# A change to a kernel

A Trainium2 kernel in raw Bass. Each change is traced through the code before it is run; then its result is given, and at the end why.

## The inputs

From the reference program:

~~~python
kernel_name = 'mk_seq_postln_d1_jaxref_r8_2f11e6'
_drawn_inputs = setup_inputs
def setup_inputs(seed: int=0):
    np.random.seed(seed)
    _w = jnp.asarray
    def _L0_attn_setup():
        import jax, jax.numpy as jnp
        import numpy as np
        EMBED = 128
        WIN = 128
        NUM_HEADS = 16
        HQ = 16
        HKV = 4
        HEAD_DIM = EMBED // NUM_HEADS
        G = HQ // HKV
        key = jax.random.key(seed)
        k = jax.random.split(key, 5)
        B, S = (1, 256)
        x = jax.random.normal(k[0], (B, S, EMBED), dtype=jnp.float32)
        Wq = jax.random.normal(k[1], (HQ * HEAD_DIM, EMBED), dtype=jnp.float32) * 0.02
        Wk = jax.random.normal(k[2], (HKV * HEAD_DIM, EMBED), dtype=jnp.float32) * 0.02
        Wv = jax.random.normal(k[3], (HKV * HEAD_DIM, EMBED), dtype=jnp.float32) * 0.02
        Wo = jax.random.normal(k[4], (EMBED, HQ * HEAD_DIM), dtype=jnp.float32) * 0.02
        return {'x': x, 'Wq': Wq, 'Wk': Wk, 'Wv': Wv, 'Wo': Wo}
    _L0_attn_in = _L0_attn_setup()
    def _L0_ffn_setup():
        import jax, jax.numpy as jnp
        import numpy as np
        TOP_K = 2
        key = jax.random.key(seed)
        ks = jax.random.split(key, 5)
        B, T, D, E, F = (2, 256, 128, 8, 256)
        scale_d = 1.0 / np.sqrt(D)
        scale_f = 1.0 / np.sqrt(F)
        return {'x': jax.random.normal(ks[0], (B, T, D), jnp.float32), 'kernel_router_DE': jax.random.normal(ks[1], (D, E), jnp.float32) * scale_d, 'kernel_gating_EDF': jax.random.normal(ks[2], (E, D, F), jnp.float32) * scale_d, 'kernel_up_EDF': jax.random.normal(ks[3], (E, D, F), jnp.float32) * scale_d, 'kernel_down_EFD': jax.random.normal(ks[4], (E, F, D), jnp.float32) * scale_f}
    _L0_ffn_in = _L0_ffn_setup()
    _d = {'L0_attn_x': _L0_attn_in['x'], 'L0_attn_Wq': _L0_attn_in['Wq'], 'L0_attn_Wk': _L0_attn_in['Wk'], 'L0_attn_Wv': _L0_attn_in['Wv'], 'L0_attn_Wo': _L0_attn_in['Wo'], 'L0_ffn_kernel_router_DE': _L0_ffn_in['kernel_router_DE'], 'L0_ffn_kernel_gating_EDF': _L0_ffn_in['kernel_gating_EDF'], 'L0_ffn_kernel_up_EDF': _L0_ffn_in['kernel_up_EDF'], 'L0_ffn_kernel_down_EFD': _L0_ffn_in['kernel_down_EFD']}
    _x0 = _d['L0_attn_x']
    _d['L0_attn_x'] = jax.random.normal(jax.random.fold_in(jax.random.key(seed), 1), (2, 2048, 128), dtype=_x0.dtype)
    del _x0
    return _d
def setup_inputs(seed=0):
    import zlib
    import numpy as np
    out = dict(_drawn_inputs(seed))
    spreads = {}
    factors = {'L0_attn_Wq': 8.0, 'L0_attn_Wk': 8.0, 'L0_attn_Wv': 2.886}
    for name, (base, spread) in spreads.items():
        noise = np.random.default_rng([zlib.crc32(name.encode()), seed]).standard_normal(out[name].shape)
        drawn = base * np.exp(spread * noise) if base else spread * noise
        out[name] = jnp.asarray(drawn.astype(out[name].dtype))
    for name, factor in factors.items():
        out[name] = (out[name] * factor).astype(out[name].dtype)
    return out
~~~

## The kernel

This version passes the check below. Parts that the changes do not touch are left out, as marked.

~~~python
from contextlib import ExitStack
import numpy as np
import concourse.bass as bass
from concourse import mybir
F32 = mybir.dt.float32
F32R = mybir.dt.float32r
BF16 = mybir.dt.bfloat16
I32 = mybir.dt.int32
ALU = mybir.AluOpType
ACT = mybir.ActivationFunctionType
AX = mybir.AxisListType
P = 128
D = 128
SEQ = 2048
NB = 2
TOK = NB * SEQ
NT = TOK // P
TPS = SEQ // P
KV, G, HD = 4, 4, 8
NR, NV = 2, 2
GT = 4 * P
NGR = TOK // GT
TC = G * P
E, F = 8, 256
FH = F // P
NH = E * FH
SCALE = 1.0 / float(np.sqrt(np.float32(HD)))
BIG = 1e30
EPS = 1e-5
RSQRT_SEED = 0x5F3759DF
KA, KB = 48, 50
RING = 8
RT_OPS = 20
RT_TILES = 8
SL_OPS = 8
TB_OPS = 19
TB_ROWS = 13
PARTS = [(0, 16), (16, 27), (27, 32)]
NPH = len(PARTS)
CAP = SEQ + P
NJ = SEQ // P
SLOTS = 40
BLOCKS = [2 * (b - a) + E for a, b in PARTS]
UNIT = [(ph, i) for ph in range(NPH) for i in range(BLOCKS[ph] // 2)]
EW = 5 * F
ROWS = E * CAP + E * P
NU = len(UNIT)
LAST_UNIT = [max(k for k in range(NU) if UNIT[k][0] == ph) for ph in range(NPH)]
XIN, YOUT, YIN = 6, 8, 16
SETS = [(0, 20), (20, 24), (24, 28), (28, 31), (31, 32)]
CB_TILE, CB_SET = 4, 12
def combined_before(t):
    return CB_TILE * t + CB_SET * sum(b <= t for a, b in SETS)
def set_of(t):
    return next(i for i, (a, b) in enumerate(SETS) if a <= t < b)
def part_of(t):
    return next(ph for ph, (a, b) in enumerate(PARTS) if a <= t < b)
RANKED = [(0, 8), (8, 16), (16, 24), (24, 27), (27, 32)]
def groups(ph):
    return [r for r, (a, b) in enumerate(RANKED) if a == PARTS[ph][0]][0], [r for r, (a, b) in enumerate(RANKED) if b == PARTS[ph][1]][0] + 1
C_ID = 0
C_REV = C_ID + P
C_ADD = C_REV + E
C_DREP = C_ADD + 32
C_SEL = C_DREP + 32
C_VSEL = C_SEL + 2
C_BLK = C_VSEL + 2
C_ROW = C_BLK + 16
C_LO = C_ROW + 2
C_RUN = C_LO + 2
C_J = C_RUN + E
C_LE = C_J + NJ
C_I = C_LE + E * E
C_IROW = C_I + SLOTS
C_F32_END = C_IROW + SLOTS
C_ONEQ = C_F32_END
C_AL = C_ONEQ + P
C_AR = C_AL + 32
C_ONEK = C_AR + 32
C_BL = C_ONEK + P
C_BR = C_BL + 64
C_BEFORE = C_BR + 64
C_ALL = C_BEFORE + P
C_END = C_ALL + P
M_ONEQ, M_AL, M_AR, M_ONEK, M_BL, M_BR, M_BEFORE, M_ALL, M_END = (
    c - C_ONEQ for c in (C_ONEQ, C_AL, C_AR, C_ONEK, C_BL, C_BR, C_BEFORE, C_ALL, C_END))
FIRST = -4
def first_of_batch(t):
    return t % TPS == 0
def last_of_batch(t):
    return t % TPS == TPS - 1
def a_items(t):
    return [0, 1, 2, 3] + ([] if last_of_batch(t) else [4])
def b_items(t):
    return [i for i in range(5) if not (i == 0 and first_of_batch(t)) and not (i == 3 and last_of_batch(t))]
ITEMS = []
# ... lines 97 to 101 left out
AT = {it: n for n, it in enumerate(ITEMS)}
COUNT = {}
# ... lines 104 to 106 left out
N_A = sum(it[0] == "A" for it in ITEMS)
N_B = len(ITEMS) - N_A
def b_done(t):
    return COUNT["B", t, b_items(t)[-1]]
def rounds(t):
    full = [i for i in b_items(t) if i < 4]
    halves = ([] if first_of_batch(t) else [(4, 0)]) + ([] if last_of_batch(t) else [(4, 1)])
    pieces = [(i, None) for i in full] + halves
    if len(full) == 3:
        pieces = [(full[0], None), (full[1], None), (full[2], None), halves[0]]
    return [pieces[n:n + 2] for n in range(0, len(pieces), 2)]
ROUND_AT = {}
# ... lines 119 to 121 left out
ITEM_ROUND = {}
# ... lines 123 to 126 left out
B_LIST = [it for it in ITEMS if it[0] == "B"]
def ln_group(s):
    m = (s - 5) // 4
    return m if (s - 5) % 4 == 0 and 0 <= m < NGR else None
def x_tile(s):
    t = s - 6
    return t if 0 <= t < NT else None
def lg_group(s):
    m = (s - 10) // 4
    return m if (s - 10) % 4 == 0 and 0 <= m < NGR else None
RT_AT, RANK_AT, SLOT_AT = {}, {}, {}
# ... lines 138 to 155 left out
EXP_AT = {s_: (e[0], 0) for s_, e in RT_AT.items() if e[1][0] == 0}
EXP_AT.update({s_ - (e[1][0] == 18 and e[0] == NT // RT_TILES - 1): (e[0], 1) for s_, e in RT_AT.items()
               if any(a_ <= 18 < b_ for a_, b_ in e[1:])})
def projected(s):
    for n in range(1, NGR):
        first = FIRST if n == 1 else 4 * n - 7
        for what, at in (("q", first), ("k", first + (1 if n == 1 else 2)), ("v", first + 3)):
            if s == at:
                return n, what
    return None
TAIL_END = NT + 14
SMALL, STEP_OF = {}, {}
# ... lines 168 to 176 left out
    if s_ in RANK_AT:
        SMALL["rk", RANK_AT[s_]] = len(SMALL) + 1
    for key_ in SMALL:
        STEP_OF.setdefault(key_, s_)
def k_ready(n):
    return 5 * n + 4
def attention_moe(nc, x, xT, wq, wk, wv, wo, wr, wgu, wd, consts, out, q_scr, xs, ys):
    with ExitStack() as ctx:
        def sb(name, shape, dt=F32):
            return ctx.enter_context(nc.sbuf_tensor(name, shape, dt))
        def sem(name):
            return ctx.enter_context(nc.semaphore(name))
        cst = sb("cst", [P, C_F32_END])
# ... lines 190 to 193 left out
        wq_sb = sb("wq_sb", [P, P])
        wk_sb = sb("wk_sb", [P, P])
        wv_sb = sb("wv_sb", [P, KV * HD])
        wo_sb = sb("wo_sb", [P, D])
        wr_sb = sb("wr_sb", [P, E])
        xt = sb("xt", [P, 2, 2 * GT])
        vs = sb("vs", [P, 8, 32])
        xr = sb("xr", [P, NT, D])
        qs = sb("qs", [P, GT])
        qh = sb("qh", [P, GT], F32R)
        ql = sb("ql", [P, GT], F32R)
        ks = sb("ks", [P, GT])
        kh = sb("kh", [P, GT], F32R)
# ... lines 207 to 252 left out
        pX = [ctx.enter_context(nc.psum_tensor(f"pX{i}", [P, 2, 512], F32)) for i in range(3)]
        pV = ctx.enter_context(nc.psum_tensor("pV", [P, 512], F32))
        pM = ctx.enter_context(nc.psum_tensor("pM", [P, 512], F32))
# ... lines 256 to 267 left out
        xt_in = sem("xt_in")
        m_psum = sem("m_psum")
        m_evac = sem("m_evac")
        p0_psum = sem("p0_psum")
        v0_copied = sem("v0_copied")
        k_ops = sem("k_ops")
        q_split = sem("q_split")
        v_done = sem("v_done")
        q_out = sem("q_out")
        q_in = sem("q_in")
        q_first = sem("q_first")
        a_psum = sem("a_psum")
        a_max = sem("a_max")
        nm_done = sem("nm_done")
        nm_in = sem("nm_in")
# ... lines 283 to 319 left out
        def wait(eng, s, n):
            if n > 0:
                eng.wait_ge(s, n)
        def pair(item):
            return pX[AT[item] % 3]
        def wait_pair(eng, item):
            n = AT[item] - 3
            if n >= 0:
                old = ITEMS[n]
                eng.wait_ge(a_max if old[0] == "A" else exp_done, COUNT[old])
        def tile(t):
            return xr[:, t, :]
        def rows_done(eng, ph):
            last = LAST_UNIT[ph] + 1
            for j in range(YOUT):
                wait(eng, s_ys[j], 16 * len(range(j, last, YOUT)))
        def rows_combined(eng, t):
            eng.wait_ge(cb_ops, combined_before(t) + 2)
        def write_queries(eng, n, j):
            for g in range(G):
                eng.dma_start(q_scr[n % 2][j].rearrange("a p c g t -> (a p) c g t")[:, :, g, :],
                              (qh, ql)[j][32 * g:32 * g + 32, :].bitcast(F32).rearrange("p (c t) -> p c t", t=32)
                              ).then_inc(q_out, 16)
        def read_queries(eng, n, j):
            for pr in range(NR):
                row = 64 * pr + 16 * j
                eng.dma_start(q[row:row + 16, n % 2].bitcast(F32).rearrange("p s c -> p (s c)"),
                              q_scr[n % 2][(0, 1, 0)[j], pr].rearrange("p c g t -> p (c g t)")).then_inc(q_in, 16)
        def read_first_queries(eng, j, first, last, done):
            for pr in range(NR):
                row = 64 * pr + 16 * j
                eng.dma_start(q[row:row + 16, 0, first:last].bitcast(F32).rearrange("p s c -> p (s c)"),
                              q_scr[0][(0, 1, 0)[j], pr, :, 4 * first:4 * last].rearrange("p c g t -> p (c g t)")).then_inc(done, 16)
        NORMS = 12
        TABLE_0 = {27: (0, 5), 30: (5, TB_ROWS)}
        ZEROS_AT = (19, 26)
        TABLE_AT = (13, 18)
        COMBINE_AT = []
        for t in range(NT):
            COMBINE_AT.append(max([LAST_UNIT[part_of(t)] + 5] + [n + 1 for n in COMBINE_AT[-1:]]))
        MOE_STEPS = {0: [NT], 1: [NT + 1], 4: [NT + 2, NT + 3], 5: [NT + 4, NT + 5]}
        MOE_STEPS.update({k: [NT + k] for k in range(6, 14)})
        block = ctx.enter_context(nc.Block())
        @block.sync
        def _(sp):
            xg = xT.rearrange("d (n t) -> d n t", t=2 * GT)
            sp.dma_start(xt[:, 0, :], xg[:, 0, :]).then_inc(xt_in, 16)
            sp.dma_start(wq_sb[:], wq).then_inc(s_wq, 16)
            sp.dma_start(wk_sb[:], wk).then_inc(s_wk, 16)
            sp.dma_start(cst[:], consts[:, 0:C_F32_END]).then_inc(s_cst, 16)
            sp.dma_start(wv_sb[:], wv).then_inc(s_wv, 16)
            sp.wait_ge(xt_in, 16)
            sp.dma_start(xt[:, 1, :], xg[:, 1, :]).then_inc(xt_in, 16)
            def queries_out(n):
                wait(sp, q_in, 96 * (n - 1))
                if n == 2:
                    sp.wait_ge(q_first, 96)
                for j in range(2):
                    sp.wait_ge(q_split, 2 * n + j + 1)
                    write_queries(sp, n, j)
            def queries_in(n):
                sp.wait_ge(q_out, 128 * (n + 1))
                if n >= 2:
                    sp.wait_ge(b_psum, b_done(4 * (n - 2) + 3))
                for j in range(3):
                    read_queries(sp, n, j)
            def rows_at(places, most):
                return nc.values_load_multi_w_load_instructions(
                    places, engines=[mybir.EngineType.SP], min_val=0, max_val=most,
                    skip_runtime_bounds_check_because="counts of at most 2048 tokens an expert, made on the chip")[1]
            def zeros_last(ph):
                sp.wait_ge(s_none, 1)
                sp.dma_start(xs[ph][E * CAP:, :].rearrange("(j p) c -> p j c", p=P),
                             none[:].rearrange("p (o c) -> p o c", o=1).broadcast_to([P, E, D])).then_inc(s_fill[ph], 16)
            def zeros_behind(ph, first, last):
                if first == 0:
                    sp.wait_ge(sl_ops, groups(ph)[1] * SL_OPS)
                for row in rows_at(ends[0:1, ph, first:last], E * CAP - P):
                    sp.dma_start(xs[ph][bass.ds(row, P), :], none[:]).then_inc(s_fill[ph], 16)
            def step(s):
                if 0 <= s + 1 < NT:
                    a = s + 1
                    sp.wait_ge(m_evac, SMALL["nm", a])
                    wait(sp, nm_in, 64 * a)
                    for v in range(KV):
                        row = 64 * (v // 2) + KA + v % 2
                        sp.dma_start(
                            q[row:row + 1, (a // 4) % 2, a % 4, :].bitcast(F32).rearrange("o (c t) -> o c t", c=4),
                            stage[4 * v:4 * v + 4, a % 2, :].bitcast(F32)).then_inc(nm_in, 16)
                for n in range(1, NGR):
                    if s == (FIRST + 1 if n == 1 else 4 * n - 6):
                        queries_out(n)
                    if s == 4 * n - 4:
                        queries_in(n)
                    if s == 4 * n - 4 and n + 1 < NGR:
                        sp.wait_ge(m_evac, SMALL["v", n])
                        sp.wait_ge(xt_in, 16 * (n + 1))
                        sp.dma_start(xt[:, (n + 1) % 2, :], xg[:, n + 1, :]).then_inc(xt_in, 16)
                if s % 4 == 0 and 0 <= s < NT:
                    sp.dma_start(xr[:, s:s + 4, :], x.rearrange("(t p) d -> p t d", p=P)[:, s:s + 4, :]
                                 ).then_inc(s_z[s // 4 % 2], 16)
                if s in (15, 17, 19):
                    zeros_last((s - 15) // 2)
                if s == 27:
                    zeros_behind(0, 0, E)
                if s == 13:
                    sp.dma_start(we_parts[:, :, 4 * F:].bitcast(F32), wd.rearrange("p (e c) -> p e c", e=E)).then_inc(s_wd, 16)
                if 2 <= s < 10 and s % 2 == 0:
                    c = (s - 2) // 2
                    wait(sp, s_split, 2 * c)
                    sp.dma_start(raw[:], wgu[:, c * 1024:(c + 1) * 1024]).then_inc(s_raw, 16)
            sp.wait_ge(q_split, 1)
            write_queries(sp, 0, 0)
            sp.wait_ge(q_out, 128)
            read_first_queries(sp, 0, 0, 1, q_first)
            read_first_queries(sp, 2, 0, 1, q_first)
            read_first_queries(sp, 0, 1, 4, q_in)
            read_first_queries(sp, 2, 1, 4, q_in)
            for s in range(FIRST, NT):
                step(s)
            def rows_in(k):
                ph, i = UNIT[k]
                if i == 0:
                    sp.wait_ge(tb_ops, ph * TB_OPS + TB_ROWS)
                    sp.wait_ge(s_xs[ph], 32 * (PARTS[ph][1] - PARTS[ph][0]))
                    sp.wait_ge(s_fill[ph], 16 * (E + 1))
                if k == 0:
                    sp.wait_ge(m_evac, SMALL["v", NGR - 1])
                if k >= XIN:
                    sp.wait_ge(t_psum, k - XIN + 1)
                for h, row in enumerate(rows_at(tab[0:1, ph, 0, 2 * i:2 * i + 2], ROWS - P)):
                    sp.dma_start(xin[:, k % XIN, h], xs[ph][bass.ds(row, P), :]).then_inc(s_xin[k % XIN], 16)
            def results_out(first, last):
                sp.wait_ge(n2_done, last)
                sp.dma_start(out.rearrange("(t p) d -> p t d", p=P)[:, first:last, :], xr[:, first:last, :]).then_inc(s_out, 16)
# ... lines 455 to 463 left out
            results_out(NT - 1, NT)
            sp.wait_ge(s_out, 16 * (NGR + 1))
        @block.gpsimd
        def _(pool):
# ... lines 468 to 470 left out
            def spread_keys(n, v):
                c0 = (16 * n) % (SEQ // 32)
                return pool.tensor_scalar(kx[:, c0:c0 + 16, v, :], kh[:].bitcast(F32).rearrange("p (c k) -> p c k", k=32),
                                          cst[:, C_ROW + v:C_ROW + v + 1], cst[:, C_SEL + v:C_SEL + v + 1],
                                          ALU.mult, ALU.add)
            def spread_values(n):
                if n >= 4:
                    t = min(4 * (n - 4) + 4, TPS - 1)
                    pool.wait_ge(pv_done, ROUND_AT[t, len(rounds(t)) - 1])
                c0 = (8 * n) % (SEQ // 64)
                pool.tensor_tensor(
                    vx[:, c0:c0 + 8, :, 0:16], vs[:].rearrange("p c (a e) -> p c a e", a=NR),
                    cst[:, C_BLK:C_BLK + 16].rearrange("p (c a e) -> p c a e", c=1, a=1).broadcast_to([P, 8, NR, 16]),
                    ALU.mult).then_inc(v_done, 1)
            def project(n, what):
                if what == "k":
                    done = k_ready(n - 1)
                    pool.wait_ge(m_evac, SMALL["k", n])
                    pool.wait_ge(k_ops, done)
                    pool.tensor_copy(kh[:], ks[:]).then_inc(k_ops, 1)
                    pool.wait_ge(k_ops, done + 1)
                    pool.tensor_scalar(kt[:], kh[:].bitcast(F32), cst[:, C_LO:C_LO + 1], None, ALU.mult).then_inc(k_ops, 1)
                    pool.wait_ge(k_ops, done + 2)
                    pool.tensor_tensor(kh[:], ks[:], kt[:], ALU.subtract).then_inc(k_ops, 1)
                    pool.wait_ge(k_ops, done + 3)
                    if n >= 4:
                        pool.wait_ge(b_psum, b_done(min(4 * (n - 4) + 4, TPS - 1)))
                    for v in range(NV):
                        spread_keys(n, v).then_inc(k_ops, 1)
                if what == "q":
                    pool.wait_ge(m_evac, SMALL["q", n])
                    pool.wait_ge(q_out, 128 * n)
                    pool.tensor_copy(qh[:], qs[:]).then_inc(q_split, 1)
                    pool.wait_ge(q_split, 2 * n + 1)
                    pool.tensor_tensor(ql[:], qs[:], qh[:].bitcast(F32), ALU.subtract).then_inc(q_split, 1)
                if what == "v":
                    pool.wait_ge(m_evac, SMALL["v", n])
                    spread_values(n)
            pool.wait_ge(s_cst, 16)
            pool.wait_ge(k_ops, 2)
            spread_keys(0, 1).then_inc(k_ops, 1)
            pool.wait_ge(v0_copied, 1)
            pool.wait_ge(s_zero, 2)
            spread_values(0)
            def norm(m):
                a, y, h = (nw[:, m % 2, i, :] for i in range(3))
                pool.wait_ge(ln_seed, 2 * m + 2)
                for n in range(NORMS):
                    wait(pool, ln_ops, m * NORMS + n)
                    if n % 4 == 0:
                        op = pool.tensor_tensor(h, y, y, ALU.mult)
                    elif n % 4 == 1:
                        op = pool.tensor_tensor(h, h, a, ALU.mult)
                    elif n % 4 == 2:
                        op = pool.tensor_scalar(h, h, -0.5, 1.5, ALU.mult, ALU.add)
                    else:
                        op = pool.tensor_tensor(y, y, h, ALU.mult)
                    op.then_inc(ln_ops, 1)
                pool.wait_ge(ln_ops, m * NORMS + NORMS)
                for i in range(4):
                    pool.tensor_scalar(tile(4 * m + i), tile(4 * m + i), mv[:, m % 2, i, 0:1], y[:, i:i + 1],
                                       ALU.subtract, ALU.mult).then_inc(x1_done, 1)
            def split_weights(c):
                rows = raw[:].rearrange("p (e f) -> p e f", e=2)
                hi, lo = (we_parts[:, 2 * c:2 * c + 2, i * 2 * F:(i + 1) * 2 * F] for i in range(2))
                pool.wait_ge(s_raw, 16 * c + 16)
                pool.tensor_copy(hi, rows).then_inc(s_split, 1)
                pool.wait_ge(s_split, 2 * c + 1)
                pool.tensor_tensor(lo, rows, hi.bitcast(F32), ALU.subtract).then_inc(s_split, 1)
# ... lines 540 to 549 left out
            def rows_back(t):
                ph = part_of(t)
                if t == PARTS[ph][0]:
                    pool.wait_ge(tb_ops, (ph + 1) * TB_OPS)
                    rows_done(pool, ph)
                if t >= YIN:
                    rows_combined(pool, t - YIN)
                for k in range(2):
                    pool.indirect_dma_start(yin[:, t % YIN, k, :], None, ys[ph][:, :],
                                            bass.IndirectOffsetOnAxis(ap=source[:, t, k:k + 1], axis=0),
                                            bounds_check=BLOCKS[ph] * P - 1, oob_is_err=False).then_inc(s_yin[t % YIN], 16)
            def step(s):
                if projected(s) is not None:
                    project(*projected(s))
                if s == 28:
                    for t in range(12, 16):
                        sort_rows(t)
                if ln_group(s) is not None:
                    norm(ln_group(s))
                if 3 <= s < 11 and s % 2 == 1:
                    split_weights((s - 3) // 2)
                if 20 <= s < 28:
                    sort_rows(s - 20)
                if s == 27:
                    for t in range(8, 12):
                        sort_rows(t)
# ... lines 576 to 588 left out
        def _(pe):
            def q_cols(t, rows, pr, a, b):
                return q[64 * pr:64 * pr + rows, (t // 4) % 2, t % 4, a * P:b * P]
            def k_cols(rows, pr, a, b):
                return kx[64 * pr:64 * pr + rows, a:b].rearrange("p c v k -> p (c v k)")
            def mask_rows(pr, a, b):
                return mask[64 * pr:64 * pr + 64, a:b]
# ... lines 596 to 638 left out
                def triangle(pr, a, b, cols):
                    return pe.matmul(bank[:, pr, a * P:b * P].rearrange("p (c g t) -> p c g t", g=G, t=32),
                                     mask_rows(pr, M_ONEK, M_ONEK + P),
                                     mask_rows(pr, cols, cols + 32 * (b - a)).rearrange(
                                         "p (c o t) -> p c o t", o=1, t=32).broadcast_to([64, b - a, G, 32]),
                                     start=False, stop=True, skip_group_check=True)
# ... lines 645 to 665 left out
            def values(t, n):
                first = [True, True]
                if n == 0:
                    wait(pe, att_done, t)
                    need = t if last_of_batch(t) else t + 1
                    pe.wait_ge(v_done, need // 4 + 1)
                pieces = rounds(t)[n]
                pe.wait_ge(exp_done, max(COUNT["B", t, i] for i, half in pieces))
# ... lines 674 to 685 left out
            def maxima(a):
                pe.wait_ge(nm_done, a + 1)
                return pe.matmul(pM[:, 0:P], nmz[:, a % 2, :], identr[:], start=True, stop=True,
                                 skip_group_check=True)
            def sums(t):
                pe.wait_ge(oT_done, t + 1)
                for at, cols in ((0, C_ADD), (P, C_DREP)):
                    for g in range(G):
                        mm = pe.matmul(pV[32 * g:32 * g + 32, at:at + P], cst[:, cols:cols + 32],
                                       po[:].rearrange("p (c g t) -> p c g t", c=4, g=G)[:, :, g, :], start=at == 0, stop=True, skip_group_check=True)
                mm.then_inc(nd_psum, 1)
            def output(t):
                pe.wait_ge(att_done, t + 1)
                pe.matmul(pM[:, 256:384], attT[:], wo_sb[:], start=True, stop=True,
                          skip_group_check=True).then_inc(y_psum, 1)
            def turn(t):
                pe.wait_ge(x1_done, t + 1)
                return pe.transpose(pM[:, P:2 * P], tile(t), ident)
            def logits(m):
                pe.wait_ge(m_evac, SMALL["x1T", 4 * m + 3])
                for t in range(4 * m, 4 * m + 4):
                    mm = pe.matmul(pM[:, (t % 4) * E:(t % 4 + 1) * E], x1T[:, t % 8 * P:(t % 8 + 1) * P], wr_sb[:],
                                   start=t % 4 == 0, stop=True, skip_group_check=True)
                mm.then_inc(m_psum, 1)
# ... lines 710 to 716 left out
                for t in range(nt):
                    mm = pe.matmul(cols[:, t + 1:], mask[:, M_ALL:M_ALL + P],
                                   msk[:, at + t:at + t + 1, :].broadcast_to([P, nt - t, E]), start=False, stop=True,
                                   skip_group_check=True)
                mm.then_inc(m_psum, 1)
            def tokens(n):
                return xt[:, n % 2, :].rearrange("p (c o k) -> p c o k", o=2, k=32)[:, :, 0, :]
            def values_of(bank, n):
                for c in range(8):
                    mm = pe.matmul(bank[:, c * 32:(c + 1) * 32], xt[:, n % 2, c * P:(c + 1) * P], wv_sb[:],
                                   start=c == 0, stop=True, skip_group_check=True)
                return mm
            def project(n, what):
                pe.wait_ge(xt_in, 16 * (n + 1))
                if what == "k":
                    mm = pe.matmul(pM[:], wk_sb[:], tokens(n), start=True, stop=True, skip_group_check=True)
                elif what == "q":
                    mm = pe.matmul(pM[:], wq_sb[:], tokens(n), start=True, stop=True, skip_group_check=True)
                else:
                    mm = values_of(pM, n)
                mm.then_inc(m_psum, 1)
            def a_item(t, i):
                if 0 <= t < NT and i in a_items(t):
                    scores_a(t, i)
            def b_item(t, i):
                if 0 <= t < NT and i in b_items(t):
                    scores_b(t, i)
            def has(t):
                return 0 <= t < NT
            def step(s):
                if s == -2:
                    pe.wait_ge(s_const, 4)
                if s == 1:
                    pe.wait_ge(s_wts, 32)
                a_item(s + 2, 0)
                b_item(s, 0)
                if has(s - 1):
                    values(s - 1, 1)
                if has(s + 1) or x_tile(s) is not None:
                    wait(pe, z_done, min(s - 1, NT))
                    at = SMALL["nm", s + 1] if has(s + 1) else SMALL["x1T", x_tile(s)]
                    wait(pe, m_evac, at - 1)
                if has(s + 1):
                    mm = maxima(s + 1)
                if x_tile(s) is not None:
                    mm = turn(x_tile(s))
                if has(s + 1) or x_tile(s) is not None:
                    mm.then_inc(m_psum, int(has(s + 1)) + int(x_tile(s) is not None))
                a_item(s + 2, 1)
                if has(s - 1):
                    for n in range(2, len(rounds(s - 1))):
                        values(s - 1, n)
                b_item(s, 1)
                a_item(s + 2, 2)
                small = projected(s)
                if small is not None and small[1] == "v":
                    wait(pe, m_evac, SMALL[small[::-1]] - 1)
                    project(*small)
                if lg_group(s) is not None:
                    pe.wait_ge(m_evac, SMALL["lg", lg_group(s)] - 1)
                    logits(lg_group(s))
                if has(s - 1):
                    sums(s - 1)
                if s == NT:
                    gate_up(0)
                if small is not None and small[1] != "v":
                    wait(pe, m_evac, SMALL[small[::-1]] - 1)
                    project(*small)
                if s in RANK_AT:
                    wait(pe, z_done, min(s - 1, NT))
                    pe.wait_ge(m_evac, SMALL["rk", RANK_AT[s]] - 1)
                    ranks(RANK_AT[s])
                b_item(s, 2)
                a_item(s + 2, 3)
                b_item(s, 3)
                a_item(s + 2, 4)
                if has(s):
                    values(s, 0)
                b_item(s, 4)
                if has(s - 1):
                    wait(pe, m_evac, max((SMALL[key] for key in SMALL if STEP_OF[key] <= s), default=0))
                    output(s - 1)
            pe.wait_ge(xt_in, 16)
            pe.wait_ge(s_wq, 16)
            pe.matmul(pX[0][:, 0, :], wq_sb[:], tokens(0), start=True, stop=True, skip_group_check=True).then_inc(p0_psum, 1)
            pe.wait_ge(s_wk, 16)
            pe.matmul(pX[0][:, 1, :], wk_sb[:], tokens(0), start=True, stop=True, skip_group_check=True).then_inc(p0_psum, 1)
            pe.wait_ge(s_wv, 16)
            values_of(pX[1][:, 0, :], 0).then_inc(p0_psum, 1)
            for s in range(FIRST, -2):
                step(s)
            pe.wait_ge(k_ops, k_ready(0))
            pe.wait_ge(q_split, 2)
            pe.wait_ge(v0_copied, 1)
            for s in range(-2, NT):
                step(s)
# ... lines 813 to 817 left out
            def turn_rows(k):
                pe.wait_ge(s_xin[k % XIN], 32 * (k // XIN + 1))
                wait(pe, xl_done, k)
                for h in range(2):
                    mm = pe.transpose(pX[2][:, 0, h * P:(h + 1) * P], xin[:, k % XIN, h, :], ident)
                mm.then_inc(t_psum, 1)
# ... lines 824 to 844 left out
            def turn_hidden(k):
                pe.wait_ge(h_done, k + 1)
                wait(pe, hT_done, k)
                if k == 0:
                    pe.wait_ge(att_done, NT)
                for i in range(2 * FH):
                    mm = pe.transpose(pV[:, i * P:(i + 1) * P], hid[:, k % 2, i * P:(i + 1) * P], ident)
                mm.then_inc(hT_psum, 1)
# ... lines 853 to 881 left out
        def _(act):
            act.dma_start(mraw[:], consts[:, C_ONEQ:C_END]).then_inc(s_mask, 16)
            act.dma_start(wo_sb[:], wo).then_inc(s_wts, 16)
            act.dma_start(wr_sb[:], wr).then_inc(s_wts, 16)
            act.wait_ge(p0_psum, 1)
            act.activation(qh[:], pX[0][:, 0, :], ACT.Copy, scale=SCALE).then_inc(q_split, 1)
            act.wait_ge(p0_psum, 2)
            act.activation(kh[:], pX[0][:, 1, :], ACT.Copy).then_inc(k_ops, 1)
            act.wait_ge(q_split, 2)
            write_queries(act, 0, 1)
            act.wait_ge(p0_psum, 3)
            act.activation(vs[:].rearrange("p c e -> p (c e)"), pX[1][:, 0, 0:256], ACT.Copy).then_inc(v0_copied, 1)
            act.wait_ge(k_ops, 2)
            act.wait_ge(s_cst, 16)
            act.activation(kx[:, 0:16, 0, :], kh[:].bitcast(F32).rearrange("p (c k) -> p c k", k=32), ACT.Identity,
                           bias=cst[:, C_SEL:C_SEL + 1], scale=cst[:, C_ROW:C_ROW + 1]).then_inc(k_ops, 1)
            act.copy(identr[:], ident).then_inc(s_const, 1)
            act.wait_ge(s_zero, 2)
# ... lines 900 to 907 left out
            def project(n, what):
                act.wait_ge(m_psum, SMALL[what, n])
                if what == "k":
                    act.wait_ge(k_ops, k_ready(n - 1))
                    act.activation(ks[:], pM[:], ACT.Copy).then_inc(m_evac, 1)
                elif what == "q":
                    act.wait_ge(q_split, 2 * n)
                    act.activation(qs[:], pM[:], ACT.Copy, scale=SCALE).then_inc(m_evac, 1)
                else:
                    act.wait_ge(v_done, n)
                    act.activation(vs[:].rearrange("p c e -> p (c e)"), pM[:, 0:256], ACT.Copy).then_inc(m_evac, 1)
            def exps(t, i):
                if not (0 <= t < NT and i in b_items(t)):
                    return
                item = ("B", t, i)
                n = COUNT[item]
                act.wait_ge(b_psum, n)
                if n > RING:
                    old = B_LIST[n - 1 - RING]
                    act.wait_ge(pv_done, ITEM_ROUND[old[1], old[2]])
                dst = probs[:, (n - 1) % RING]
                src = pair(item)
                if i == 4 and (first_of_batch(t) or last_of_batch(t)):
                    cols = slice(256, 512) if first_of_batch(t) else slice(0, 256)
                    act.activation(dst[:, :, cols], src[:, :, cols], ACT.Exp).then_inc(exp_done, 1)
                else:
                    act.activation(dst, src[:], ACT.Exp).then_inc(exp_done, 1)
            def step(s):
                exps(s, 0)
                if 0 <= s + 1 < NT:
                    a = s + 1
                    act.wait_ge(m_psum, SMALL["x1T", x_tile(s)] if x_tile(s) is not None else SMALL["nm", a])
                    wait(act, nm_in, 64 * (a - 1))
                    act.activation(stage[:, a % 2, :], pM[0:4 * KV, 0:P], ACT.Copy).then_inc(m_evac, 1)
                t = x_tile(s)
                if t is not None:
                    act.wait_ge(m_psum, SMALL["x1T", t])
                    act.copy(x1T[:, t % 8 * P:(t % 8 + 1) * P], pM[:, P:2 * P]).then_inc(m_evac, 1)
                if 0 <= s - 1 < NT:
                    act.wait_ge(pv_done, ROUND_AT[s - 1, len(rounds(s - 1)) - 1])
                    wait(act, nd_psum, s - 1)
                    act.copy(po[:], pV[:]).then_inc(oT_done, 1)
                exps(s, 1)
                if projected(s) is not None and s >= -2:
                    project(*projected(s))
                m = lg_group(s)
                if m is not None:
                    act.wait_ge(m_psum, SMALL["lg", m])
                    act.copy(lgs[:, 4 * m:4 * m + 4, :], pM[:, 0:4 * E].rearrange("p (t e) -> p t e", e=E)).then_inc(m_evac, 1)
                r = RANK_AT.get(s)
                if r is not None:
                    n = RANKED[r][1] - RANKED[r][0] + 1
                    act.wait_ge(m_psum, SMALL["rk", r])
                    wait(act, sl_ops, (r - 1) * SL_OPS)
                    act.copy(rk[:, r % 2, 0:n], pM[:, 0:n * E].rearrange("p (t e) -> p t e", e=E)).then_inc(m_evac, 1)
                exps(s, 2)
                exps(s, 3)
                if s <= NT:
                    routing_exps(s)
                exps(s, 4)
# ... lines 968 to 979 left out
            def round_rows(k):
                act.wait_ge(t_psum, k + 1)
                wait(act, g_psum, k - 1)
                if k == 0:
                    act.wait_ge(q_out, 128 * NGR)
                act.copy(xh[:, k % 2, :], pX[2][:, 0, 0:2 * P]).then_inc(xh_done, 1)
            def silu(k):
                if k == 0:
                    act.wait_ge(pv_done, len(ROUND_AT))
                act.wait_ge(g_psum, k + 1)
                wait(act, h_done, k - 1)
                act.activation(sg[:, k % 2, :].rearrange("p (h f) -> p h f", h=2), pX[k % 2][:, :, 0:F],
                               ACT.Silu).then_inc(sg_done, 1)
            def hidden_out(k):
                act.wait_ge(hT_psum, k + 1)
                wait(act, d_psum, k - 1)
                act.copy(hidT[:, k % 2, :], pV[:]).then_inc(hT_done, 1)
            def rows_made(k):
                act.wait_ge(d_psum, k + 1)
                if k >= YOUT:
                    act.wait_ge(s_ys[k % YOUT], 16 * (k // YOUT))
                act.copy(ysb[:, k % YOUT].rearrange("p h d -> p (h d)"), pX[2][:, 1, 0:2 * D]).then_inc(y_done, 1)
                ph, i = UNIT[k]
                act.wait_ge(y_done, k + 1)
                act.dma_start(ys[ph].rearrange("(i h p) d -> i p h d", h=2, p=P)[i], ysb[:, k % YOUT]).then_inc(s_ys[k % YOUT], 16)
            def normalised(t):
                if t in (a for a, b in SETS):
                    act.wait_ge(cb_ops, combined_before(SETS[set_of(t)][1]))
                act.activation(tile(t), tile(t), ACT.Identity, bias=nw2[:, 2, t:t + 1],
                               scale=nw2[:, 1, t:t + 1]).then_inc(n2_done, 1)
# ... lines 1010 to 1031 left out
        def _(dve):
            def each(v):
                return v.rearrange("p (t o) -> p t o", o=1).broadcast_to([P, RT_TILES, E])
            def rt_op(m, n):
# ... lines 1036 to 1041 left out
                if n == 0:
                    dve.wait_ge(m_evac, SMALL["lg", 2 * m + 1])
                if n == 2:
                    dve.wait_ge(rt_exp, m * 2 + 1)
# ... lines 1046 to 1048 left out
                def largest(dst, src):
                    return dve.tensor_reduce(dst, src, AX.X, ALU.max)
# ... lines 1051 to 1091 left out
            def slot_op(r, n):
# ... lines 1093 to 1099 left out
                if n == 0:
                    dve.wait_ge(m_evac, SMALL["rk", r])
                wait(dve, sl_ops, r * SL_OPS + n)
                if n == 0:
# ... lines 1104 to 1127 left out
                def along(v, n):
                    return v.rearrange("p (o e) -> p o e", o=1).broadcast_to([P, n, v.shape[1]])
                def over(v, n):
                    return v.rearrange("p (i o) -> p i o", o=1).broadcast_to([P, v.shape[1], n])
                def const(c, n):
                    return cst[:, c:c + n]
# ... lines 1134 to 1193 left out
            def negated(t):
                parts = 1 if last_of_batch(t) else 2
                dve.wait_ge(a_max, COUNT["A", t, a_items(t)[-1]])
                if t >= 2:
                    dve.wait_ge(m_psum, SMALL["nm", t - 2])
                dve.tensor_reduce(nmz[:, t % 2, 0:4 * KV].rearrange("p (r v c) -> p r c v", r=NR, v=NV),
                                  mp[:, t % 2, 0:parts].rearrange("p n r c v -> p r c v n"),
                                  AX.X, ALU.max, negate=True).then_inc(nm_done, 1)
            def step(s):
                t, a = s - 1, s + 2
                m, *ops = RT_AT.get(s, (0, (0, 0), (0, 0), (0, 0)))
                largest_score(a, 0)
                if 0 <= t - 1 < NT:
                    dve.wait_ge(st_done, t)
                    dve.bn_aggr(mv[:, ((t - 1) // 4) % 2, (t - 1) % 4, :], st6[:, (t - 1) % 4, :]).then_inc(mv_done, 1)
                g = ln_group(s)
                if g is not None:
                    y = nw[:, g % 2, 1, :]
                    dve.wait_ge(mv_done, 4 * g + 4)
                    if g >= 2:
                        dve.wait_ge(x1_done, 4 * (g - 1))
                    dve.tensor_scalar(nw[:, g % 2, 0, :], mv[:, g % 2, :, 1], EPS, None, ALU.add).then_inc(ln_seed, 1)
                    dve.wait_ge(ln_seed, 2 * g + 1)
                    dve.tensor_scalar(y.bitcast(I32), nw[:, g % 2, 0, :].bitcast(I32), -0.5, float(RSQRT_SEED),
                                      ALU.mult, ALU.add).then_inc(ln_seed, 1)
                if s in SLOT_AT:
                    for n in range(SL_OPS):
                        slot_op(SLOT_AT[s], n)
                for n in range(*TABLE_0.get(s, (0, 0))):
                    if s < 30:
                        table_op(0, n)
                if s not in (30, 31):
                    for n in range(*ops[0]):
                        rt_op(m, n)
                largest_score(a, 1)
                largest_score(a, 2)
                if 0 <= t < NT:
                    dve.wait_ge(nd_psum, t + 1)
                    wait(dve, att_done, t)
                    dve.reciprocal(rden[:], pV[:, P:2 * P]).then_inc(den_done, 1)
                    dve.wait_ge(den_done, t + 1)
                    wait(dve, y_psum, t)
                    dve.tensor_tensor(attT[:], pV[:, 0:P], rden[:], ALU.mult).then_inc(att_done, 1)
                largest_score(a, 3)
                largest_score(a, 4)
                if 0 <= a < NT:
                    negated(a)
                if s in (30, 31):
                    for n in range(*ops[0]):
                        rt_op(m, n)
                for n in range(*TABLE_0.get(s, (0, 0))):
                    if s >= 30:
                        table_op(0, n)
                if 0 <= t < NT:
                    if t % 4 == 0:
                        dve.wait_ge(s_z[t // 4 % 2], 16 * (t // 8 + 1))
                    dve.wait_ge(y_psum, t + 1)
                    dve.tensor_tensor(tile(t), pM[:, 256:384], tile(t), ALU.add).then_inc(z_done, 1)
                for n in range(*ops[1]):
                    rt_op(m, n)
                if 0 <= t < NT:
                    if t >= 4:
                        dve.wait_ge(mv_done, t - 3)
                    dve.wait_ge(z_done, t + 1)
                    dve.bn_stats(st6[:, t % 4, :], tile(t)).then_inc(st_done, 1)
                for n in range(*ops[2]):
                    rt_op(m, n)
# ... lines 1261 to 1265 left out
            dve.scalar_tensor_tensor(kh[:], kh[:].bitcast(F32), cst[:, C_LO + 1:C_LO + 2], pX[0][:, 1, :], ALU.mult,
                                     ALU.add).then_inc(k_ops, 1)
            dve.wait_ge(m_psum, SMALL["q", 1])
            dve.tensor_scalar(qs[:], pM[:], SCALE, None, ALU.mult).then_inc(m_evac, 1)
            dve.wait_ge(m_psum, SMALL["k", 1])
            dve.tensor_copy(ks[:], pM[:]).then_inc(m_evac, 1)
            for s in range(-2, NT):
                step(s)
            def rest_rows(k):
                dve.wait_ge(xh_done, k + 1)
                wait(dve, g_psum, k - 1)
                dve.tensor_tensor(xl[:, k % 2, :], pX[2][:, 0, 0:2 * P], xh[:, k % 2, :].bitcast(F32),
                                  ALU.subtract).then_inc(xl_done, 1)
            def hidden(k):
                dve.wait_ge(sg_done, k + 1)
                wait(dve, hT_psum, k - 1)
                dve.tensor_tensor(hid[:, k % 2, :].rearrange("p (h f) -> p h f", h=2),
                                  sg[:, k % 2, :].rearrange("p (h f) -> p h f", h=2), pX[k % 2][:, :, F:2 * F],
                                  ALU.mult).then_inc(h_done, 1)
# ... lines 1285 to 1360 left out
    row = np.arange(P) % 64
# ... lines 1362 to 1382 left out
def kernel(L0_attn_x, L0_attn_Wq, L0_attn_Wk, L0_attn_Wv, L0_attn_Wo, L0_ffn_kernel_router_DE,
# ... lines 1384 to 1387 left out
    wk = np.zeros((D, NR, 64), np.float32)
    wk[:, :, 0:KA] = np.broadcast_to(
        np.asarray(L0_attn_Wk).T.reshape(D, NR, 1, NV * HD), (D, NR, 3, NV * HD)).reshape(D, NR, KA)
    wk = wk.reshape(D, P)
    arrays = {
        "x": x,
        "xT": np.ascontiguousarray(np.broadcast_to(
            x.T.reshape(D, TOK // 32, 1, 32), (D, TOK // 32, 2, 32)).reshape(D, 2 * TOK)),
        "wq": np.ascontiguousarray(
            np.asarray(L0_attn_Wq).reshape(KV, G, HD, D).transpose(3, 1, 0, 2).reshape(D, P)),
        "wk": wk,
        "wv": np.ascontiguousarray(np.asarray(L0_attn_Wv).T),
        "wo": np.ascontiguousarray(np.asarray(L0_attn_Wo).reshape(D, KV, G, HD).transpose(2, 1, 3, 0).reshape(P, D)),
        "wr": np.ascontiguousarray(L0_ffn_kernel_router_DE),
# ... lines 1402 to 1405 left out
        "consts": constants(),
    }
    nc = bacc.Bacc("TRN2", target_bir_lowering=False, num_devices=1)
    ins = [nc.dram_tensor(n, a.shape, mybir.dt.from_np(a.dtype), kind="ExternalInput").ap() for n, a in arrays.items()]
    out = nc.dram_tensor("out", (TOK, D), F32, kind="ExternalOutput").ap()
    q_scr = nc.dram_tensor("q_scr", (2, 2, NR, 16, GT // 32, G, 32), F32, kind="Internal").ap()
    xs = [nc.dram_tensor(f"xs{b}", (ROWS, D), F32, kind="Internal").ap() for b in range(NPH)]
    ys = [nc.dram_tensor(f"ys{b}", (BLOCKS[b] * P, D), F32, kind="Internal").ap() for b in range(NPH)]
    attention_moe(nc, *ins, out, q_scr, xs, ys)
    r = run_bass_kernel_spmd(nc, [arrays], core_ids=[0])
    return r.results[0]["out"].reshape(NB, SEQ, D)
~~~

## The check

Each version is built for the chip and then run in the instruction-level simulator with its race detector on. The run must end, and the outputs must be finite and agree with the reference within bounds. A version can fail by a data race, a semaphore race, a deadlock, NaN or inf, wrong values, a read of memory that it has not written, or a refusal by the build. The simulator fills memory that was never written with NaN and refuses most reads of bytes that still belong to an earlier tile.

## Change 1, to the kernel above

~~~diff
--- before.py
+++ after.py
@@ -180,7 +180,7 @@
         STEP_OF.setdefault(key_, s_)
 def k_ready(n):
     return 5 * n + 4
-def attention_moe(nc, x, xT, wq, wk, wv, wo, wr, wgu, wd, consts, out, q_scr, xs, ys):
+def attention_moe(nc, x, xT, wq, wk, wv, wo, wr, wgu, wd, consts, out, q_scr, v_scr, xs, ys):
     with ExitStack() as ctx:
         def sb(name, shape, dt=F32):
             return ctx.enter_context(nc.sbuf_tensor(name, shape, dt))
@@ -197,6 +197,7 @@
         wo_sb = sb("wo_sb", [P, D])
         wr_sb = sb("wr_sb", [P, E])
         xt = sb("xt", [P, 2, 2 * GT])
+        vd = sb("vd", [P, 4, 32])
         vs = sb("vs", [P, 8, 32])
         xr = sb("xr", [P, NT, D])
         qs = sb("qs", [P, GT])
@@ -273,6 +274,8 @@
         k_ops = sem("k_ops")
         q_split = sem("q_split")
         v_done = sem("v_done")
+        v_out = sem("v_out")
+        v_in = sem("v_in")
         q_out = sem("q_out")
         q_in = sem("q_in")
         q_first = sem("q_first")
@@ -362,14 +365,14 @@
         block = ctx.enter_context(nc.Block())
         @block.sync
         def _(sp):
-            xg = xT.rearrange("d (n t) -> d n t", t=2 * GT)
-            sp.dma_start(xt[:, 0, :], xg[:, 0, :]).then_inc(xt_in, 16)
+            xg = xT.rearrange("d (n t) -> d n t", t=GT)
+            sp.dma_start(xt[:, 0, 0:GT], xg[:, 0, :]).then_inc(xt_in, 16)
             sp.dma_start(wq_sb[:], wq).then_inc(s_wq, 16)
             sp.dma_start(wk_sb[:], wk).then_inc(s_wk, 16)
             sp.dma_start(cst[:], consts[:, 0:C_F32_END]).then_inc(s_cst, 16)
             sp.dma_start(wv_sb[:], wv).then_inc(s_wv, 16)
             sp.wait_ge(xt_in, 16)
-            sp.dma_start(xt[:, 1, :], xg[:, 1, :]).then_inc(xt_in, 16)
+            sp.dma_start(xt[:, 1, 0:GT], xg[:, 1, :]).then_inc(xt_in, 16)
             def queries_out(n):
                 wait(sp, q_in, 96 * (n - 1))
                 if n == 2:
@@ -383,6 +386,17 @@
                     sp.wait_ge(b_psum, b_done(4 * (n - 2) + 3))
                 for j in range(3):
                     read_queries(sp, n, j)
+            def values_out(n):
+                wait(sp, v_in, 64 * n)
+                sp.dma_start(v_scr.rearrange("(c p) e -> p c e", p=P), vd[:]).then_inc(v_out, 16)
+            def values_in(n):
+                sp.wait_ge(v_out, 16 * (n + 1))
+                wait(sp, v_done, n)
+                for a in range(2):
+                    for o in range(2):
+                        row = 64 * a + 32 * o
+                        sp.dma_start(vs[row:row + 32, :, :], v_scr.rearrange("(c a k) e -> a k c e", a=2, k=32)[a]
+                                     ).then_inc(v_in, 16)
             def rows_at(places, most):
                 return nc.values_load_multi_w_load_instructions(
                     places, engines=[mybir.EngineType.SP], min_val=0, max_val=most,
@@ -414,7 +428,13 @@
                     if s == 4 * n - 4 and n + 1 < NGR:
                         sp.wait_ge(m_evac, SMALL["v", n])
                         sp.wait_ge(xt_in, 16 * (n + 1))
-                        sp.dma_start(xt[:, (n + 1) % 2, :], xg[:, n + 1, :]).then_inc(xt_in, 16)
+                        sp.dma_start(xt[:, (n + 1) % 2, 0:GT], xg[:, n + 1, :]).then_inc(xt_in, 16)
+                for n in range(NGR):
+                    if s == (-2 if n == 0 else STEP_OF["v", n] + 1):
+                        values_in(n)
+                    if n and s == STEP_OF["v", n]:
+                        sp.wait_ge(m_evac, SMALL["v", n])
+                        values_out(n)
                 if s % 4 == 0 and 0 <= s < NT:
                     sp.dma_start(xr[:, s:s + 4, :], x.rearrange("(t p) d -> p t d", p=P)[:, s:s + 4, :]
                                  ).then_inc(s_z[s // 4 % 2], 16)
@@ -435,6 +455,8 @@
             read_first_queries(sp, 2, 0, 1, q_first)
             read_first_queries(sp, 0, 1, 4, q_in)
             read_first_queries(sp, 2, 1, 4, q_in)
+            sp.wait_ge(v0_copied, 1)
+            values_out(0)
             for s in range(FIRST, NT):
                 step(s)
             def rows_in(k):
@@ -474,6 +496,7 @@
                                           cst[:, C_ROW + v:C_ROW + v + 1], cst[:, C_SEL + v:C_SEL + v + 1],
                                           ALU.mult, ALU.add)
             def spread_values(n):
+                pool.wait_ge(v_in, 64 * (n + 1))
                 if n >= 4:
                     t = min(4 * (n - 4) + 4, TPS - 1)
                     pool.wait_ge(pv_done, ROUND_AT[t, len(rounds(t)) - 1])
@@ -504,14 +527,11 @@
                     pool.wait_ge(q_split, 2 * n + 1)
                     pool.tensor_tensor(ql[:], qs[:], qh[:].bitcast(F32), ALU.subtract).then_inc(q_split, 1)
                 if what == "v":
-                    pool.wait_ge(m_evac, SMALL["v", n])
                     spread_values(n)
             pool.wait_ge(s_cst, 16)
             pool.wait_ge(k_ops, 2)
             spread_keys(0, 1).then_inc(k_ops, 1)
-            pool.wait_ge(v0_copied, 1)
             pool.wait_ge(s_zero, 2)
-            spread_values(0)
             def norm(m):
                 a, y, h = (nw[:, m % 2, i, :] for i in range(3))
                 pool.wait_ge(ln_seed, 2 * m + 2)
@@ -559,6 +579,8 @@
                                             bass.IndirectOffsetOnAxis(ap=source[:, t, k:k + 1], axis=0),
                                             bounds_check=BLOCKS[ph] * P - 1, oob_is_err=False).then_inc(s_yin[t % YIN], 16)
             def step(s):
+                if s == -2:
+                    spread_values(0)
                 if projected(s) is not None:
                     project(*projected(s))
                 if s == 28:
@@ -720,9 +742,9 @@
                                    skip_group_check=True)
                 mm.then_inc(m_psum, 1)
             def tokens(n):
-                return xt[:, n % 2, :].rearrange("p (c o k) -> p c o k", o=2, k=32)[:, :, 0, :]
+                return xt[:, n % 2, 0:GT]
             def values_of(bank, n):
-                for c in range(8):
+                for c in range(4):
                     mm = pe.matmul(bank[:, c * 32:(c + 1) * 32], xt[:, n % 2, c * P:(c + 1) * P], wv_sb[:],
                                    start=c == 0, stop=True, skip_group_check=True)
                 return mm
@@ -890,7 +912,7 @@
             act.wait_ge(q_split, 2)
             write_queries(act, 0, 1)
             act.wait_ge(p0_psum, 3)
-            act.activation(vs[:].rearrange("p c e -> p (c e)"), pX[1][:, 0, 0:256], ACT.Copy).then_inc(v0_copied, 1)
+            act.activation(vd[:].rearrange("p c e -> p (c e)"), pX[1][:, 0, 0:P], ACT.Copy).then_inc(v0_copied, 1)
             act.wait_ge(k_ops, 2)
             act.wait_ge(s_cst, 16)
             act.activation(kx[:, 0:16, 0, :], kh[:].bitcast(F32).rearrange("p (c k) -> p c k", k=32), ACT.Identity,
@@ -914,8 +936,8 @@
                     act.wait_ge(q_split, 2 * n)
                     act.activation(qs[:], pM[:], ACT.Copy, scale=SCALE).then_inc(m_evac, 1)
                 else:
-                    act.wait_ge(v_done, n)
-                    act.activation(vs[:].rearrange("p c e -> p (c e)"), pM[:, 0:256], ACT.Copy).then_inc(m_evac, 1)
+                    act.wait_ge(v_out, 16 * n)
+                    act.activation(vd[:].rearrange("p c e -> p (c e)"), pM[:, 0:P], ACT.Copy).then_inc(m_evac, 1)
             def exps(t, i):
                 if not (0 <= t < NT and i in b_items(t)):
                     return
@@ -1391,8 +1413,7 @@
     wk = wk.reshape(D, P)
     arrays = {
         "x": x,
-        "xT": np.ascontiguousarray(np.broadcast_to(
-            x.T.reshape(D, TOK // 32, 1, 32), (D, TOK // 32, 2, 32)).reshape(D, 2 * TOK)),
+        "xT": np.ascontiguousarray(x.T),
         "wq": np.ascontiguousarray(
             np.asarray(L0_attn_Wq).reshape(KV, G, HD, D).transpose(3, 1, 0, 2).reshape(D, P)),
         "wk": wk,
@@ -1409,8 +1430,9 @@
     ins = [nc.dram_tensor(n, a.shape, mybir.dt.from_np(a.dtype), kind="ExternalInput").ap() for n, a in arrays.items()]
     out = nc.dram_tensor("out", (TOK, D), F32, kind="ExternalOutput").ap()
     q_scr = nc.dram_tensor("q_scr", (2, 2, NR, 16, GT // 32, G, 32), F32, kind="Internal").ap()
+    v_scr = nc.dram_tensor("v_scr", (GT, KV * HD), F32, kind="Internal").ap()
     xs = [nc.dram_tensor(f"xs{b}", (ROWS, D), F32, kind="Internal").ap() for b in range(NPH)]
     ys = [nc.dram_tensor(f"ys{b}", (BLOCKS[b] * P, D), F32, kind="Internal").ap() for b in range(NPH)]
-    attention_moe(nc, *ins, out, q_scr, xs, ys)
+    attention_moe(nc, *ins, out, q_scr, v_scr, xs, ys)
     r = run_bass_kernel_spmd(nc, [arrays], core_ids=[0])
     return r.results[0]["out"].reshape(NB, SEQ, D)
~~~

### Trace

1. Hunks in diff order.
 - Signature: `v_scr` is added after `q_scr`.
 - SBUF: `vd` [128, 4, 32] is new, 512 bytes a partition. `vs` and `xt` keep their shapes.
 - Semaphores `v_out` and `v_in` are new.
 - SP preamble: `xg` is cut with t=GT, and loads fill `xt[:, slot, 0:GT]`.
 - `values_out` and `values_in` are new: `vd` to `v_scr`, then `v_scr` to `vs` by four DMAs.
 - SP step: a shorter `xt` reload, with values_in/values_out calls. `values_out(0)` goes before the steps.
 - Pool: `spread_values` waits on `v_in`; the `m_evac` and `v0_copied` waits go; `spread_values(0)` moves to step -2.
 - PE: `tokens` is a plain slice, and `values_of` has 4 chunks instead of 8.
 - ACT: evacuations go to `vd` from 128 PSUM columns, behind `v_out` instead of `v_done`.
 - Host: `xT` is no longer doubled; `v_scr` (512, 32) is Internal DRAM and is passed in signature order.

2. Is the layout in `vs` unchanged? Formerly each 128-column chunk held block 0, block 0 again, block 1, block 1 again, so partition 64a+32o+k of chunk c held token 64c+32a+k. Now `vd[p, c]` holds token 128c+p, and `"(c p) e -> p c e"` puts it in row 128c+p. The read `"(c a k) e -> a k c e"` with a=2, k=32 gives c=8 and row 64c+32a+k, landing on `row = 64 * a + 32 * o` plus k. For token 100: `vd[100,0]`, row 100, so c=1, a=1, k=4, at partitions 68 and 100, chunk 1. The old formula gives the same. All 128 partitions and all 8 chunks are filled.

3. Projections. `xT` is [128, 4096], so `xg` has n=8 blocks of 512. `tokens(n)` is [128, 512], in the same token order that the former o=0 selection gave. Every column read is below GT, and the loads write exactly 0:GT. `values_of` writes columns 0:128, and ACT reads `pX[1][:, 0, 0:P]` or `pM[:, 0:P]`. Only c=0 starts; chunks 1 to 3 go to columns whose bits that start cleared, so they overwrite, which is the PSUM rule of the Trainium skill. M is 128, so all quadrants are covered.

4. Can ACT overwrite `vd` while a DMA reads it? ACT writes `vd` for n=1 after `act.wait_ge(v_out, 16 * n)`, that is 16, the full count of values_out(0). For n=4 the wait is 64, four DMAs complete. For n=7 it is 112. values_out(n) itself cannot be issued before `sp.wait_ge(m_evac, SMALL["v", n])`, so no later increment can fill the count. n=0 comes behind `v0_copied`. Closed in both directions.

5. DRAM scratch. values_out(n) overwrites `v_scr` after `wait(sp, v_in, 64 * n)`: 64, 256, 448 for n=1, 4, 7. Exactly 64n has been issued by then, so all four reads of each earlier group are complete. values_in(n) waits `v_out` for 16(n+1), again the whole of what has been issued. The Trainium skill's DMA page says that only the full count means landed; partial completions cannot add up early, because no other DMA on that semaphore is in flight beyond the total.

6. `vs` itself. values_in(n) has `wait(sp, v_done, n)`, so spread_values(0..n-1) finished reading. `spread_values(n)` waits `v_in` for 64(n+1), the entire total. At n=0 no wait on `v_done` is needed: ACT no longer writes `vs`. The dropped `m_evac` wait is implied through values_out(n), v_out, values_in(n) and v_in; at n=0 `v0_copied` is implied likewise.

7. Does the schedule deadlock at the start? The steps for n=1 are q at -4, k at -3, v at -1. SP before the loop waits `q_out` 128, which ACT completes after its `write_queries(act, 0, 1)`, and `v0_copied`, which ACT makes after `p0_psum` 3. None of these needs Pool's step -2. SP step -3 runs queries_out(1), needing `q_split` 4, made by Pool in step -4. SP step -2 issues values_in(0), which Pool awaits in its step -2. Pool's k of group 1 sits in step -3, ahead of that wait. The cycle does not form.

8. Pool's v of group 1, in step -1, waits `v_in` 128, which SP issues only in step 0, after its wait for `SMALL["nm", 1]`. Does nm 1 need Pool? It needs DVE's negated(1) in step -1, PE's scores for tile 1, and maxima(1) early in PE step 0. Group 1 keys were spread in Pool step -3, and group 1's q split is done. The inner waits of scores_a and largest_score are left out. The printed `z_done` and earlier `m_evac` waits between them come from DVE and ACT. ACT's v evacuation in step -1 needs PE's `m_psum` and `v_out` 16. SP then issues values_in(1), where `v_done` 1 is already met.

9. Middle trip, n=4. v is at step 12; SP does values_out(4) in step 12 and values_in(4) in step 13, after nm of tile 14. Pool stands in step 12 until then. Could PE step 13 before maxima need later Pool work? `turn(7)` there needs `x1_done` 8, made by norm(1) in Pool step 9. norm(2), in Pool step 13, is first needed by `turn(8)` in PE step 14. `values(12, 0)` needs `v_done` 13//4+1 = 4, met by group 3. The first need of `v_done` 5 is t=15? Tile 15 is last of its batch, so need=15 and the count is 4; tile 16 in step 16 needs 5. queries_out(5) at SP step 14 needs Pool step 13, which follows the released wait.

10. The weight splits share this queue: SP step 6 waits `s_split` 4, made in Pool step 5, which stands behind Pool step 4's wait for `v_in` 192. SP step 5 issues those reads before step 6. SP step 4's own `s_split` wait needs Pool step 3 only. No cycle.

11. Last trip, n=7: v at step 24, values_in at step 25, Pool's wait is 512 = 64*8. `rows_at` work begins at SP step 27, later. Pool's sort_rows for step 24 stands behind that wait, but it is not printed as a condition of nm 26; its body is left out. The reload `xt` for n+1 overwrites block n-1 only after `m_evac` v of n, and q and k were evacuated earlier in the ordered sequence.

12. Step and key lookup: `STEP_OF["v", n]` is evaluated only for n of at least 1. The filling of SMALL is partly left out, but the existing waits use `SMALL["v", n]` for these n, and `STEP_OF.setdefault(key_, s_)` records every key's step. values_in(n) and values_out(m) never share a step: in at -2, 0, 5, 9; out at -1, 4, 8.

13. Legality: the DMAs touch SBUF and DRAM, with partitions in dim 0 and whole 128-byte rows, on SP. ACT reads PSUM and writes SBUF fp32. Pool's `tensor_tensor` operands are unchanged and in SBUF. SBUF grows by 512 bytes and semaphores by two; the totals cannot be formed.

14. Nothing found breaks order or values. The riskiest access is Pool's read of `vs`, now filled by DMA through a reused scratch; `pool.wait_ge(v_in, 64 * (n + 1))` together with `wait(sp, v_done, n)` closes it. The remaining doubt is a cycle through unprinted waits or an alias of `vs` in left-out lines. The forecast is a pass.

Verdict before the run: it passes the check (chance of passing: 86 in 100).

### Result

The version passed the check. It also gave the right result on a Trainium2 chip.

## Why change 1 passed

A near version deadlocked:

~~~text
DeadlockException: Deadlock detected!
simulate(): machine quiescent with 14 timeline(s) still parked — deadlock:
  Core 0: SP waits for PL, PL waits for SP.
  Core 0: SP is stuck at I-76 (DMACopy, kernel.py:343): q_split (Sem119) is 2 and must be >= 3. PL I-1422 (TensorCopy, kernel.py:526) would add 1, but comes 2 instructions after I-1419, where PL is stuck; 13 more instructions would add to it.
  Core 0: PL is stuck at I-1419 (TensorTensor, kernel.py:504): v_in (Sem122) is 0 and must be >= 64. SP I-86 (DMACopy, kernel.py:398) would add 16, but come
~~~

From that version to this one:

~~~diff
--- before.py
+++ after.py
@@ -533,5 +533,4 @@
             spread_keys(0, 1).then_inc(k_ops, 1)
             pool.wait_ge(s_zero, 2)
-            spread_values(0)
             def norm(m):
                 a, y, h = (nw[:, m % 2, i, :] for i in range(3))
@@ -581,4 +580,6 @@
                                             bounds_check=BLOCKS[ph] * P - 1, oob_is_err=False).then_inc(s_yin[t % YIN], 16)
             def step(s):
+                if s == -2:
+                    spread_values(0)
                 if projected(s) is not None:
                     project(*projected(s))
~~~

The riskiest place was the start, where Pool and SP now need each other. Previously `spread_values(0)` waited on `v0_copied`, which ACT increments. Now it waits on `pool.wait_ge(v_in, 64 * (n + 1))`, that is 64 from the four DMAs of `values_in(0)`, and SP issues those in its step -2. One step earlier, in step -3, SP runs `queries_out(1)`, whose first `sp.wait_ge(q_split, 2 * n + j + 1)` needs 3; Pool supplies that in step -4 through `project(1, "q")`.

In the near version `spread_values(0)` stood in Pool's preamble, ahead of step -4. The message names this cycle: SP sits at I-76 with `q_split` 2 of 3, Pool sits at I-1419 with `v_in` 0 of 64, and the `TensorCopy` I-1422 that would raise `q_split` comes two instructions later on Pool.

`if s == -2: spread_values(0)` keeps it right: Pool does q of group 1 in step -4 and k in step -3 before it waits. The deciding rule comes from the code and the message: each queue stops at its wait, so the increment that its partner needs before it can release that wait must stand before that wait.

Buffer reuse is ordered by full totals: `v_out` 16n before ACT rewrites `vd`, `v_in` 64n before `v_scr` is rewritten, and `v_done` n before `vs` is rewritten.

The trace in hindsight. The forecast was right. Step 7 decided it: it placed Pool's q and k of group 1 at -4 and -3, ahead of the wait for `v_in`, which is the order the near version broke. Steps 4 to 6 close the reuse of `vd`, `v_scr` and `vs`; their counts 16, 64, 112 and 64, 256, 448 recount correctly. Steps 8 and 11 rested on left-out bodies of `scores_a`, `largest_score` and `sort_rows`, and step 12 on the partly left-out filling of `SMALL`. The simulator pass settles the doubt about an unseen cycle or a race on `vs` there; the separate chip run gave the right result.

To carry over. When a buffer that one engine filled directly is filled instead by DMAs issued from another queue, list, for both queues at start-up, what each does before its new wait, and check that every increment the other side needs first stands ahead of that wait.
